# A change to a kernel

A Trainium2 kernel in raw Bass. Each change is traced through the code before it is run; then its result is given, and at the end why.

## The inputs

From the reference program:

~~~python
kernel_name = 'mk_decoder_postln_d2_seqx_r8_7b1a79'
~~~

The reference program's inputs, by name, type and shape:

~~~text
x: float32 [32, 128, 128]
ctx_1024: float32 [32, 77, 128]
fside_Bx16xSxS2_0: float32 [32, 16, 128, 77]
fside_SxS2_0: float32 [128, 77]
mask_BxS2_bf0: bool [32, 77]
L0_attn_wq: float32 [128, 128]
L0_attn_wk: float32 [128, 128]
L0_attn_wv: float32 [128, 128]
L0_attn_wo: float32 [128, 128]
L0_xattn_Wq1: float32 [8, 128, 16]
L0_xattn_Wk1: float32 [8, 128, 16]
L0_xattn_Wv1: float32 [8, 128, 16]
L0_xattn_Wo1: float32 [128, 128]
L0_xattn_Wq2: float32 [8, 128, 16]
L0_xattn_Wk2: float32 [8, 128, 16]
L0_xattn_Wv2: float32 [8, 128, 16]
L0_xattn_Wo2: float32 [128, 128]
L0_xattn_E1: float32 [64, 128]
L0_xattn_D1: float32 [128, 64]
L0_xattn_E2: float32 [64, 128]
L0_xattn_D2: float32 [128, 64]
L0_xattn_g1: float32 [128]
L0_xattn_b1: float32 [128]
L0_xattn_g2: float32 [128]
L0_xattn_b2: float32 [128]
L0_xattn_g3: float32 [128]
L0_xattn_b3: float32 [128]
L0_ffn_router_w: float32 [8, 128]
L0_ffn_router_bias: float32 [8]
L0_ffn_sw1: float32 [128, 256]
L0_ffn_sw3: float32 [128, 256]
L0_ffn_sw2: float32 [256, 128]
L0_ffn_ew1: float32 [8, 128, 128]
L0_ffn_ew2: float32 [8, 128, 128]
L1_attn_ln_w: float32 [128]
L1_attn_ln_b: float32 [128]
L1_attn_W_in: float32 [128, 512]
L1_attn_conv_w: float32 [256, 1, 4]
L1_attn_conv_b: float32 [256]
L1_attn_W_xproj: float32 [256, 40]
L1_attn_W_dt: float32 [8, 256]
L1_attn_b_dt: float32 [256]
L1_attn_A_log: float32 [256, 16]
L1_attn_D_param: float32 [256]
L1_attn_W_out: float32 [256, 128]
L1_xattn_Wq: float32 [128, 128]
L1_xattn_bq: float32 [128]
L1_xattn_Wk: float32 [128, 128]
L1_xattn_bk: float32 [128]
L1_xattn_Wv: float32 [128, 128]
L1_xattn_bv: float32 [128]
L1_xattn_Wo: float32 [128, 128]
L1_xattn_bo: float32 [128]
L1_ffn_gate_W: float32 [8, 128]
L1_ffn_W_gate: float32 [8, 512, 128]
L1_ffn_W_up: float32 [8, 512, 128]
L1_ffn_W_down: float32 [8, 128, 512]
~~~

## The kernel

This version passes the check below. Parts that the changes do not touch are left out, as marked.

~~~python
from contextlib import ExitStack
import concourse.bass as bass
import numpy as np
from concourse import mybir
F32 = mybir.dt.float32
BF16 = mybir.dt.bfloat16
ALU = mybir.AluOpType
ACT = mybir.ActivationFunctionType
AX_X = mybir.AxisListType.X
P = 128
B = 32
D = 128
GB = 4
NG = B // GB
T = GB * P
# ... lines 16 to 41 left out
        ins = nc.vector.bn_stats(ln["st"][:, b, :], src[:, b, :])
    dve.drain()
    for b in range(GB):
        ins = nc.vector.bn_aggr(ln["mv"][:, b, :], ln["st"][:, b, :])
# ... lines 46 to 54 left out
        ins = nc.vector.tensor_scalar(out[:, b, :], src[:, b, :], ln["mv"][:, b, 0:1], ln["rs"][:, b:b + 1],
                                      ALU.subtract, ALU.mult)
# ... lines 57 to 60 left out
        ins = nc.vector.scalar_tensor_tensor(out[:, b, :], src[:, b, :], ln["mv"][:, b, 0:1], ln["rs"][:, b:b + 1].to_broadcast([P, D]),
                                             ALU.subtract, ALU.mult)
# ... lines 63 to 68 left out
def pipeline(eng, slot, shift, n, setup, early, prepare, step, end, second=-1, opened=(), opening={}, at={}):
# ... lines 70 to 103 left out
    with eng.Fori(0, NG // 2 - 1) as k:
        body(k * 2, 0, 2)
        body(k * 2 + 1, 1, 2)
    body(NG - 2, 0, 1)
    body(NG - 1, 1, 0)
def attention(c, tag, cross, W, wsem, wcount, xsem=None, first=None, gate=None):
# ... lines 110 to 113 left out
    UN = 2 * GB
# ... lines 115 to 117 left out
    s = c.sems(tag, "xs xTp xT kp rot q k bd vp v z zv s_ready mx ma d e sm rr ex rTp ptp pt o_ready oT yp yr y2 xw cs cTp cT rc qf bf bl ql pf pw pd hs xTl xL lg la " + LN_SEMS)
# ... lines 119 to 129 left out
    NH = UN - 1
# ... lines 131 to 140 left out
    one = sb("one", [P, 1])
    oT = sb("oT", [D, T])
    Y = sb("Y", [P, GB, D])
    if cross:
        XB = sb("XB", [P, GB, D])
        Cs = sb("Cs", [S2, GB, D])
# ... lines 147 to 151 left out
    def bank(i, rows=P, n=512):
        return PS[0:rows, i, 0:n]
# ... lines 154 to 157 left out
    def schedule(eng, prelude, body):
        prelude()
        if cross and eng is nc.tensor:
            for g in range(NG):
                body(g, g % 2, min(2, NG - 1 - g))
# ... lines 163 to 166 left out
        with eng.Fori(1 if cross else 0, NG // 2 - 1) as i:
            body(i * 2, 0, 2)
            body(i * 2 + 1, 1, 2)
        body(NG - 2, 0, 1)
        body(NG - 1, 1, 0)
    def earlier(g):
        return not isinstance(g, int) or g > 0
    with nc.Block() as block:
        @block.sync
        def _(sp):
            if first is not None:
                first["sp"](sp)
            if cross:
                sp.dma_start(Cs[:, :, :], c.dram["ctx"][:, 0:GB, :]).then_inc(s["cs"], 16)
# ... lines 181 to 184 left out
                for g in range(NG):
                    if g:
                        sp.wait_ge(s["cTp"], g + 1)
                    if g == 1:
                        sp.wait_ge(s["bl"], 16)
# ... lines 190 to 192 left out
                    if g == 0:
                        sp.dma_start(BD[:, 1].rearrange("p g j b k -> p g (j b k)"), c.dram["w5_bcr"]).then_inc(s["bl"], 16)
                        sp.dma_start(QM[:, 1], c.dram["w5_qcr"]).then_inc(s["ql"], 16)
                        sp.wait_ge(s["cTp"], 1)
                    if g + 1 < NG:
                        sp.dma_start(Cs[:, :, :], c.dram["ctx"][:, (g + 1) * GB:(g + 2) * GB, :]).then_inc(s["cs"], 16)
        @block.gpsimd
        def _(pool):
            def rows(g):
                nc.gpsimd.tensor_copy(Xs[:, :, :], group(c, g)).then_inc(s["xs"], 1)
# ... lines 203 to 216 left out
            def keys(g, par):
                if cross:
                    pool.wait_ge(s["k"], g + 1)
                    for gp in range(4):
                        r = slice(32 * gp, 32 * gp + 32)
                        pool.wait_ge(s["bf"], gp + 1)
                        if par == 1:
                            pool.wait_ge(s["bl"], 16)
# ... lines 225 to 231 left out
            def prelude():
                nc.gpsimd.memset(one[:, :], 1.0).then_inc(s["z"], 1)
# ... lines 234 to 236 left out
                rows(0)
# ... lines 238 to 244 left out
                rows(1)
# ... lines 246 to 248 left out
            def body(g, par, left):
                if left and cross:
                    if left == 2:
                        pool.wait_ge(s["xTp"], g + 2)
                        rows(g + 2)
                    keys(g + 1, 1 - par)
                if not cross:
                    if left == 2:
                        pool.wait_ge(s["xTp"], g + 2)
                        rows(g + 2)
# ... lines 259 to 275 left out
                nc.gpsimd.tensor_tensor(rx[:, :, :].rearrange("p b (h d) -> p (b h) d", d=DH), rr[:, :].rearrange("p (m o) -> p m o", o=1).to_broadcast([P, GB * H, DH]),
                                        one[:, :].rearrange("p (m o) -> p m o", o=1).to_broadcast([P, GB * H, DH]), ALU.mult).then_inc(s["ex"], 1)
# ... lines 278 to 283 left out
        def _(act):
            def exps(g, u):
                act.wait_ge(s["d"], g * UN + u + 1)
                nc.scalar.activation(E[:, u % NE], DD[:, u % 2], ACT.Exp, scale=SCALE).then_inc(s["e"], 1)
            def x_transposed(g):
                act.wait_ge(s["xTp"], g + 1)
                nc.scalar.copy(xT[:, :], bank(AUX)).then_inc(s["xT"], 1)
            def values(g, par, at=AUX):
                act.wait_ge(s["vp"], g + 1)
                nc.scalar.copy(V[:, par].rearrange("p m (j c) -> p m j c", c=32 + DH)[:, :, :, 0:DH], bank(at).rearrange("p (m j d) -> p m j d", j=HG, d=DH)).then_inc(s["v"], 1)
            def context(g, at=AUX):
                act.wait_ge(s["cTp"], g + 1)
                nc.scalar.copy(flat(cT[:, :, :]), bank(at, D, GB * S2)).then_inc(s["cT"], 1)
# ... lines 297 to 300 left out
            def logit_rows(g):
                act.wait_ge(s["xTl"], g + 1)
                nc.scalar.copy(xT[:, :], bank(AUX)).then_inc(s["xL"], 1)
# ... lines 304 to 314 left out
            def slot(g, u, left):
                act.wait_ge(s["ptp"], g * UN + u + 1)
                act.wait_ge(s["o_ready"], g * GB + u // 2)
                nc.scalar.copy(PT[:, u % NP], PS[0:KL, 4:6, :].rearrange("p i (h q) -> p (i h) q", q=P)).then_inc(s["pt"], 1)
                if u + 1 < UN or left:
# ... lines 320 to 323 left out
                    else:
                        act.wait_ge(s["hs"], g * NH + (max(u - 2, 1) if u else -1))
                    exps(g + (u + 1) // UN, (u + 1) % UN)
            def prelude():
# ... lines 328 to 331 left out
                if cross:
                    act.wait_ge(wsem, wcount)
                    nc.scalar.copy(QM[:, 0].rearrange("p g (b q) -> p g b q", b=GB), W["qc"][:, :, :].rearrange("p g (o q) -> p g o q", o=1).to_broadcast([D, 4, GB, P])).then_inc(s["qf"], 1)
# ... lines 335 to 344 left out
                exps(0, 0)
                act.wait_ge(s["ptp"], 1)
                nc.scalar.copy(PT[:, 0], PS[0:KL, 4:6, :].rearrange("p i (h q) -> p (i h) q", q=P)).then_inc(s["pt"], 1)
                exps(0, 1)
                x_transposed(1)
            def body(g, par, left):
# ... lines 351 to 365 left out
                nc.scalar.copy(rT[:, :], bank(AUX)).then_inc(s["rc"], 1)
# ... lines 367 to 372 left out
        def _(dve):
# ... lines 374 to 385 left out
            def sums(g, u):
# ... lines 387 to 389 left out
                else:
                    dve.wait_ge(s["hs"], g * NH + u + 1)
# ... lines 392 to 475 left out
        def _(pe):
# ... lines 477 to 481 left out
            def transpose_context(g, at=AUX):
# ... lines 483 to 485 left out
                for b in range(GB):
                    ins = nc.tensor.transpose(PS[0:D, at, b * S2:(b + 1) * S2], Cs[:, b, :], c.identf[0:S2, 0:S2])
# ... lines 488 to 511 left out
            def logits(g):
                pe.wait_ge(s["xL"], g + 1)
                for b in range(GB):
                    ins = nc.tensor.matmul(PS[:, AUX, b * EXPERTS:(b + 1) * EXPERTS], xT[:, b * P:(b + 1) * P], gate["w"][:, :], start=True, stop=True)
# ... lines 516 to 560 left out
            def first_projections():
                pe.wait_ge(wsem, wcount)
                if cross:
                    pe.wait_ge(gate["sem"], gate["count"])
# ... lines 565 to 636 left out
def linear_attention_block(c, W, wsem, wcount, out):
# ... lines 638 to 643 left out
    NI = NG // LANES
# ... lines 645 to 649 left out
    class Lane:
        def __init__(self, i):
# ... lines 652 to 658 left out
            self.Cs = sb("Cs", [S2, GB, D])
# ... lines 660 to 671 left out
        def bank(self, k, r=P):
            return PS[0:r, 2 * self.i + k, :]
# ... lines 674 to 687 left out
    ATTEND = {"y_T": -1.2, "y_copy": -0.9, "queries": 0.4, "keys": 1.25, "max_q": 2.5, "max_k": 2.55, "exp_q": 2.8, "exp_k": 3.25, "v": 3.4,
              "values": 5.5, "sums": 5, "pk": 6.2, "soft_T": 6.3, "soft_copy": 7.2, "products": 6.3, "diagonal": 6.6, "outputs": 7.2,
              "reshape": 8.8, "projection": 9.4, "stats": 9.6, "rstd": 10.6, "norm": 11}
    LAST = {"y_T": 25.1, "y_copy": 26.3, "hidden": 26.8, "silu": 27.3, "mlp": 29.1, "stats": 30, "rstd": 31.2, "norm": 31.8, "gain": 33.3,
# ... lines 692 to 704 left out
    with nc.Block() as block:
        @block.sync
        def _(sp):
            for g in range(NI):
                for L in lanes:
# ... lines 710 to 712 left out
                    sp.dma_start(L.Cs[:, :, :], c.dram["ctx"][:, n:n + GB, :]).then_inc(L.s["cs"], 16)
        @block.gpsimd
        def _(pool):
# ... lines 716 to 721 left out
            def rstd(k):
# ... lines 723 to 741 left out
            run(setup, {"pk": keys, "rstd": rstd}, {"rstd": rstd(3), "outer_rstd": rstd(4)}, [(16, shifted)])
        @block.scalar
        def _(act):
            def setup():
                act.wait_ge(wsem, wcount)
                act.wait_ge(wp, 2)
                nc.scalar.copy(M[:, :, :], PS[:, 0, 0:2 * D].rearrange("p (i d) -> p i d", i=2)).then_inc(ws, 1)
            def context(L, g):
                act.wait_ge(L.s["cTp"], g + 1)
                nc.scalar.copy(flat(L.cT[:, :, :]), L.bank(1)[:, 0:GB * S2]).then_inc(L.s["cT"], 1)
            def y_transposed(k):
                def stage(L, g):
                    act.wait_ge(L.s["yTp"], g * 3 + k)
                    if k == 1:
                        nc.scalar.copy(L.YT[:, :].rearrange("p (b w a) -> p b w a", b=GB, w=W8), L.bank(0).rearrange("p (b a w) -> p b w a", b=GB, w=W8)).then_inc(L.s["yT"], 1)
                    elif k == 2:
                        nc.scalar.activation(L.YT[:, :].rearrange("p (b w a) -> p b w a", b=GB, w=W8), L.bank(0).rearrange("p (b a w) -> p b w a", b=GB, w=W8),
                                             ACT.Identity, scale=W["g1"][:, 0:1], bias=W["b1"][:, 0:1]).then_inc(L.s["yT"], 1)
                        nc.scalar.activation(L.hs[:, :], L.bank(0), ACT.Identity, scale=W["g1"][:, 0:1], bias=W["b1"][:, 0:1]).then_inc(L.s["yN"], 1)
                    else:
                        nc.scalar.activation(L.YT[:, :], L.bank(0), ACT.Identity, scale=W["g2"][:, 0:1], bias=W["b2"][:, 0:1]).then_inc(L.s["yT"], 1)
                return stage
            def values(k):
                def stage(L, g):
                    act.wait_ge(L.s["v"], g * 2 + k)
                    nc.scalar.copy(flat(L.V[0:KL[k], :, :]), L.bank(1, KL[k])).then_inc(L.s["vs"], 1)
                return stage
            def exps(k, i):
                def stage(L, g):
                    n = P if i == 0 else KL[k]
                    act.wait_ge(L.s["d"], g * 4 + (2 * k + i - 1))
                    nc.scalar.activation(flat(L.E[0:n, i]), flat(L.DD[0:n, i]), ACT.Exp, scale=DH ** -0.25).then_inc(L.s["e"], 1)
                return stage
            def softmax_transposed(k):
                def stage(L, g):
                    act.wait_ge(L.s["sTp"], g * 2 + k)
                    nc.scalar.copy(L.sT[:, :], L.bank(0)).then_inc(L.s["sT"], 1)
# ... lines 779 to 782 left out
            def norm(k):
                def stage(L, g):
# ... lines 785 to 787 left out
                    for b in range(GB):
                        ins = nc.scalar.activation(L.N[:, b, :], L.part(0 if k == 3 else 1, slice(0, P), b), ACT.Identity, scale=L.rs[:, b:b + 1], bias=L.nb[:, b:b + 1])
                    ins.then_inc(L.s["n"], 1)
                return stage
            def outer_norm(L, g):
                act.wait_ge(L.s["nb"], g * 4 + 4)
                for b in range(GB):
                    ins = nc.scalar.activation(rows_of(L, g)[:, b, :], L.N[:, b, :], ACT.Identity, scale=L.rs[:, b:b + 1], bias=L.nb[:, b:b + 1])
                ins.then_inc(L.s["x"], 1)
            run(setup, {"y_copy": y_transposed, "exp_q": lambda k: exps(k, 0), "exp_k": lambda k: exps(k, 1), "values": values, "soft_copy": softmax_transposed, "norm": norm},
                {"y_copy": y_transposed(3), "silu": hidden, "norm": norm(3), "outer_norm": outer_norm}, [(-0.5, context)])
        @block.vector
        def _(dve):
# ... lines 801 to 842 left out
            def stats(k):
# ... lines 844 to 858 left out
            run(lambda: dve.wait_ge(wsem, wcount),
                {"max_q": lambda k: less_max(k, 0), "max_k": lambda k: less_max(k, 1), "sums": sums, "diagonal": diagonal, "reshape": reshape, "stats": stats},
                {"stats": stats(3), "gain": gain})
        @block.tensor
        def _(pe):
            def transposes(L, k, src, done, rows=P):
                for b in range(GB):
                    ins = nc.tensor.transpose(L.part(k, slice(0, P), b, rows), src[0:rows, b, :], c.identf[0:rows, 0:rows])
                ins.then_inc(L.s[done], 1)
            def context(L, g):
# ... lines 869 to 871 left out
                transposes(L, 1, L.Cs, "cTp", S2)
# ... lines 873 to 927 left out
            def projection(k):
                def stage(L, g):
                    pe.wait_ge(L.s["tt"], g * 2 + k)
                    halves = [slice(64 * hl, 64 * hl + 64) for hl in (0, 1)]
                    for b in range(GB):
# ... lines 933 to 937 left out
                        for w in (0, 1):
                            rows = L.TT[:, w, 4 * b:4 * b + 4, :].rearrange("p f a -> p (f a)")
                            for hl, half in enumerate(halves):
                                ins = nc.tensor.matmul(L.part(1, half, b), rows, W[f"wo{k}"][:, hl, w, :], start=False, stop=(w == 1))
# ... lines 942 to 960 left out
            pe.wait_ge(lanes[-1].s["z2"], NG // len(lanes))
# ... lines 962 to 983 left out
def routed_ffn(c, W, wsem, wcount):
# ... lines 985 to 987 left out
    SLOT = {"stats": 0, "rstd": 0, "norm": 1, "gate": 2, "other": 2, "product": 2, "activate": 3, "route1": 3, "route2": 5, "route3": 6, "route4": 6,
            "shared": 6, "start": 7, "x_T": 5, "x_copy": 7, "rows": 6}
    s = c.sems("f_", "xs xTp xT lg h1 h3 ex sg h t y0 acc0 ep ge ey acc x " + LN_SEMS)
# ... lines 991 to 1004 left out
    G = sb("G", [P, 2, T])
    Acc = sb("Acc", [P, 2, GB, D])
    ln = c.ln
    bank = lambda i, r=P: PS[0:r, i, :]
# ... lines 1009 to 1012 left out
    def pool_program(pool, opening, at):
        def rows(g, par):
            if not isinstance(g, int) or g > 0:
                pool.wait_ge(s["xTp"], g)
            nc.gpsimd.tensor_copy(Xs[:, :, :], group(c, g)).then_inc(s["xs"], 1)
        def rstd(g, par):
            ln_rstd(pool, nc, ln, s, g + 1)
        pipeline(pool, SLOT, SH, NE, lambda: None, {"rows": rows}, {}, lambda g, par, e, left: None, {"rstd": rstd}, opening=opening, at=at)
    def act_program(act, opening, at):
        def x_copy(g, par):
            act.wait_ge(s["xTp"], g + 1)
            nc.scalar.copy(xT[:, par, :], bank(0)).then_inc(s["xT"], 1)
        def activate(g, par):
            act.wait_ge(s["lg"], g + 1)
            nc.scalar.activation(el[:, :, :].rearrange("p b e -> p (b e)"), PS[:, 1, 0:GB * NE], ACT.Exp, scale=-1.0).then_inc(s["ex"], 1)
# ... lines 1028 to 1035 left out
    def dve_program(dve, opening, at):
# ... lines 1037 to 1067 left out
        def product(g, par):
            dve.wait_ge(s["sg"], g + 1)
            dve.wait_ge(s["h3"], g + 1)
            nc.vector.tensor_tensor(hs[:, :, :], PS[:, 0:2, :], sg[:, :, :], ALU.mult).then_inc(s["h"], 1)
        def start(g, par):
            dve.wait_ge(s["y0"], g + 1)
            nc.vector.tensor_tensor(flat(Acc[:, par]), bank(2), flat(group(c, g)), ALU.add).then_inc(s["acc0"], 1)
        def step(g, par, e, left):
            dve.wait_ge(s["ey"], g * NE + e + 1)
            dve.wait_ge(s["acc0"] if e == 0 else s["acc"], g + 1 if e == 0 else g * NE + e)
            for b in range(GB):
                ins = nc.vector.scalar_tensor_tensor(Acc[:, par, b, :], PS[:, 4 + e % 2, b * D:(b + 1) * D], comb[:, par, b, e:e + 1], Acc[:, par, b, :], ALU.mult, ALU.add)
            ins.then_inc(s["acc"], 1)
        def stats(g, par):
            dve.wait_ge(s["acc"], g * NE + NE)
            ln_stats(dve, nc, Acc[:, par], ln, s, g + 1)
        def norm(g, par):
            ln_apply(dve, nc, group(c, g), Acc[:, par], ln, s, g + 1, s["x"])
        pipeline(dve, SLOT, SH, NE, lambda: dve.wait_ge(wsem, wcount), {},
                 {"product": product, "route1": route(1), "route2": route(2), "route3": route(3), "route4": route(4), "start": start}, step,
                 {"stats": stats, "norm": norm}, opening=opening, at=at)
    def pe_program(pe, opening, at):
# ... lines 1090 to 1096 left out
        def gate(g, par):
# ... lines 1098 to 1101 left out
            if not isinstance(g, int) or g > 0:
                pe.wait_ge(s["acc0"], g)
# ... lines 1104 to 1109 left out
                ins = nc.tensor.matmul(bank(i), W["sw3"][:, i * P:(i + 1) * P], xT[:, par, :], start=True, stop=True)
            ins.then_inc(s["h3"], 1)
        def shared(g, par):
            pe.wait_ge(s["h"], g + 1)
            for b in range(GB):
                for i in range(SC):
                    ins = nc.tensor.matmul(PS[:, 2, b * D:(b + 1) * D], hs[:, i, b * P:(b + 1) * P], W["sw2"][:, i, :], start=(i == 0), stop=(i == SC - 1))
            ins.then_inc(s["y0"], 1)
        def hidden(g, par, e):
            if not first(g, e):
                pe.wait_ge(s["ge"], g * NE + e - 1)
            nc.tensor.matmul(bank(6 + e % 2), W["ew1"][:, e, :], xT[:, par, :], start=True, stop=True).then_inc(s["ep"], 1)
        def step(g, par, e, left):
            if isinstance(g, int) and g == 0 and e == 0:
                hidden(0, 0, 0)
                hidden(0, 0, 1)
            pe.wait_ge(s["ge"], g * NE + e + 1)
            if not first(g, e):
                pe.wait_ge(s["acc"], g * NE + e - 1)
            for b in range(GB):
                ins = nc.tensor.matmul(PS[:, 4 + e % 2, b * D:(b + 1) * D], G[:, e % 2, b * P:(b + 1) * P], W["ew2"][:, e, :], start=True, stop=True)
            ins.then_inc(s["ey"], 1)
            if e + 2 < NE:
                hidden(g, par, e + 2)
            elif left:
                hidden(g + 1, 1 - par, e + 2 - NE)
        pipeline(pe, SLOT, SH, NE, lambda: pe.wait_ge(wsem, wcount), {"x_T": transpose}, {"gate": gate, "other": other, "shared": shared}, step, {}, opening=opening, at=at)
    return ctx, s, pool_program, act_program, dve_program, pe_program
# ... lines 1138 to 1145 stand in the diff
                     "dA dBu h hC o yacc y1 yp ng nb tw x " + LN_SEMS + " ist imv ilv irs")
    bs = list(c.sems("m_", " ".join(f"bs{i}" for i in range(RB))).values())
    cr = list(c.sems("m_", " ".join(f"cr{i}" for i in range(RB))).values())
    si = {k: s["i" + k] for k in LN_SEMS.split()}
    ctx = ExitStack()
    sb = lambda n, sh, dt=F32: c.sb("m_" + n, sh, dt, ctx)
    Xn = sb("Xn", [P, GB, D])
    xnT = sb("xnT", [D, GB, DC - 1 + P])
    Wc = sb("Wc", [D, DC, CH * P])
    U2 = sb("U2", [P, 2, CH, T])
    SZ = sb("SZ", [P, 2, CH, T])
    DT = sb("DT", [P, 2, CH, T])
    DU = sb("DU", [P, CH, T])
    Bs, Cs = sb("Bs", [P, RB, T]), sb("Cs", [P, RB, T])
    E1 = sb("E1", [P, CH, T])
    E2 = sb("E2", [P, CH, T])
    L = sb("L", [P, CH, T])
    YG = sb("YG", [P, CH, T])
    xd = sb("xd", [40, T])
    A = sb("A", [P, CH, NS])
    nm, no = sb("nm", [P, 3, GB]), sb("no", [P, 2, GB])
    twice, Dp = sb("twice", [P, P]), sb("Dp", [P, CH, P])
    dA = sb("dA", [P, NA, CH, GB, P])
    hst = sb("h", [P, NH, CH, T])
    hC = sb("hC", [P, NY, CH, T])
    ln, iln = c.ln, {k: (c.sb("m_i" + k, v.shape, F32, ctx) if k not in ("half", "eps") else v) for k, v in c.ln.items()}
    bank = lambda i, r=P: PS[0:r, i, :]
    pair = lambda i: PS[:, i:i + CH, :]
    bl = lambda ap: ap.rearrange("p (b l) -> p b l", b=GB)
    wide = lambda ap: ap.rearrange("p (o t) -> p o t", o=1).to_broadcast([P, CH, T])
# ... lines 1176 to 1185 stand in the diff
                 "dt_b_c": 6.5, "parts": 11.4, "dt0": 7.5, "dt1": 7.6, "dt_bias": 13.1, "exps": 13.2, "logs": 13.3, "corrected0": 10.5, "corrected1": 10.6,
                 "softplus": 11.5, "inputs": 11.6, "z0": 8.5, "z1": 9.5, "z_copy0": 14.4, "z_copy1": 15.4},
             2: {"inner_stats": 3.5, "inner_rstd": 3.6, "inner_norm": 9.6, "xn_T": 10.5, "xn_copy": 16.4, "x0": 11.5, "x1": 12.5, "x2": 13.5, "x3": 14.5, "silus": 19.4,
# ... lines 1189 to 1195 stand in the diff
    def run(setup, step, stages):
        setup()
        due = [(G, step, G // NS, G % NS) for G in range(NG * NS)]
        for name, stage in stages.items():
            for g in range(1) if name == "first_inputs" else range(1 if name in LATER else 0, NG):
                if g or name not in OPEN:
                    at = EARLY[g][name] if name in EARLY.get(g, ()) else g * NS + OWN[name]
                    due.append((at, lambda g, n, stage=stage: stage(g, g % 2), g, 0))
        for _, what, g, n in sorted(due, key=lambda d: d[0]):
            what(g, n)
    def opening(stages):
        return {n: st for n, st in stages.items() if n in OPEN}
    with nc.Block() as block:
        @block.sync
        def _(sp):
            sp.dma_start(Wc[:, :, :], c.dram["w4_cwr"]).then_inc(s["cw"], 16)
            def store(g):
                sp.wait_ge(s["xd"], g + 1)
                if g >= 2:
# ... lines 1215 to 1234 stand in the diff
        def _(pool):
            def setup():
                nc.gpsimd.memset(nm[:, 2, :], -1.0).then_inc(s["mone"], 1)
                nc.gpsimd.memset(xnT[:, :, 0:DC - 1], 0.0).then_inc(s["xp0"], 1)
                nc.gpsimd.memset(dA[:, :, :, :, 0:1], 0.0).then_inc(s["z0"], 1)
                pool.wait_ge(wsem, wcount)
                pool.wait_ge(s["mone"], 1)
                pool.wait_ge(s["xp0"], 1)
            def fold():
                pool.wait_ge(s["cw"], 16)
                nc.gpsimd.tensor_tensor(Wc[:, :, :], Wc[:, :, :], W["win"][:, 0:CH * P].rearrange("p (o e) -> p o e", o=1).to_broadcast([D, DC, CH * P]), ALU.mult).then_inc(s["wc"], 1)
            def inner_norm(g, par):
                if g:
                    pool.wait_ge(s["n"], g)
                ln_rstd(pool, nc, iln, si, g + 1)
                pool.wait_ge(si["rs"], g + 1)
                nc.gpsimd.tensor_tensor(nm[:, 0, :], iln["mv"][:, :, 0], iln["rs"][:, :], ALU.mult).then_inc(s["nm"], 1)
                pool.wait_ge(s["nm"], g * 2 + 1)
                nc.gpsimd.tensor_tensor(nm[:, 1, :], nm[:, 0, :], nm[:, 2, :], ALU.mult).then_inc(s["nm"], 1)
                if g == 0:
                    fold()
            def corrected(part):
                def stage(g, par):
                    if part == 0:
                        pool.wait_ge(s["c1"], g)
                        nc.gpsimd.tensor_tensor(one(E1), one(E1), one(E2), ALU.subtract).then_inc(s["t"], 1)
                    else:
                        pool.wait_ge(s["t"], g * 2 - 1)
                        nc.gpsimd.tensor_tensor(one(L), one(L), one(E1), ALU.add).then_inc(s["t"], 1)
                return stage
            def softplus(g, par):
                pool.wait_ge(s["t"], g * 2)
                nc.gpsimd.tensor_tensor(one(DT[:, par]), one(DT[:, par]), one(L), ALU.add).then_inc(s["dt"], 1)
# ... lines 1268 to 1279 stand in the diff
            def norm(g, par):
                pool.wait_ge(s["mv"], g + 1)
                nc.gpsimd.tensor_tensor(ln["lv"][:, :], ln["mv"][:, :, 1], ln["eps"][:, :], ALU.add).then_inc(s["lv"], 1)
                nc.gpsimd.tensor_tensor(no[:, 0, :], ln["mv"][:, :, 0], nm[:, 2, :], ALU.mult).then_inc(s["ng"], 1)
                pool.wait_ge(s["lv"], g + 1)
                nc.gpsimd.tensor_tensor(ln["rs"][:, :], ln["lv"][:, :], ln["half"][:, :], ALU.pow).then_inc(s["rs"], 1)
                pool.wait_ge(s["rs"], g + 1)
                pool.wait_ge(s["ng"], g + 1)
                nc.gpsimd.tensor_tensor(no[:, 1, :], no[:, 0, :], ln["rs"][:, :], ALU.mult).then_inc(s["nb"], 1)
            stages = {"inner_rstd": inner_norm, "corrected0": corrected(0), "corrected1": corrected(1), "softplus": softplus, "inputs": inputs, "rstd": norm}
            setup()
            routed_pool(pool, opening(stages), OPEN)
            run(lambda: None, step, stages)
        @block.scalar
        def _(act):
            def setup():
                act.wait_ge(wsem, wcount)
                act.wait_ge(s["xp0"], 1)
                act.wait_ge(s["z0"], 1)
                nc.scalar.activation(A[:, :, :], W["alog"][:, :, :], ACT.Exp).then_inc(s["A"], 1)
                act.wait_ge(s["A"], 1)
                nc.scalar.activation(A[:, :, :], A[:, :, :], ACT.Copy, scale=-1.0).then_inc(s["A"], 1)
                act.wait_ge(s["A"], 2)
                for ch in range(CH):
                    nc.scalar.activation(Dp[:, ch, :], c.identf[:, :], ACT.Copy, scale=W["dp"][:, ch:ch + 1]).then_inc(s["tw"], 1)
                nc.scalar.activation(twice[:, :], c.identf[:, :], ACT.Copy, scale=2.0).then_inc(s["tw"], 1)
            def inner_norm(g, par):
# ... lines 1307 to 1309 left out
                for b in range(GB):
                    ins = nc.scalar.activation(Xn[:, b, :], X[:, g * GB + b, :], ACT.Identity, scale=iln["rs"][:, b:b + 1], bias=nm[:, 1, b:b + 1])
                ins.then_inc(s["n"], 1)
            def normalised(g, par):
                act.wait_ge(s["xnp"], g + 1)
                nc.scalar.activation(xnT[:, :, DC - 1:DC - 1 + P], bl(bank(0)), ACT.Identity, scale=W["lnw"][:, 0:1], bias=W["lnb"][:, 0:1]).then_inc(s["xnT"], 1)
            def z_copied(ch):
                def stage(g, par):
                    act.wait_ge(s["z"], g * CH + ch + 1)
                    if g >= 2:
                        act.wait_ge(s["y1"], g - 1)
                    nc.scalar.copy(SZ[:, par, ch, :], bank(0)).then_inc(s["zc"], 1)
# ... lines 1322 to 1325 left out
            def silus(g, par):
                if g >= 2:
                    act.wait_ge(s["yacc"], (g - 2) * NS + 1)
                for k, ch in enumerate((1, 0)):
                    act.wait_ge(s["xpc"], g * CH + k + 1)
                    nc.scalar.activation(U2[:, par, ch, :], aux(g, ch), ACT.Silu, bias=W["cb"][:, ch:ch + 1]).then_inc(s["u"], 1)
                if g:
                    gates(g - 1)
                    nc.scalar.preload_act_table_set("natural_log_exp_and_others")
            def last_gates(g, par):
                if g == NG - 1:
                    gates(g)
            def parts(g, par):
                act.wait_ge(s["bcp"], g + 1)
                if g:
                    act.wait_ge(s["bcs"], 16 * g)
                nc.scalar.copy(xd[:, :], bank(0, 40)).then_inc(s["xd"], 1)
            def step_sizes(g, par):
                if g:
                    act.wait_ge(s["dt"], g)
                for ch in range(CH):
                    act.wait_ge(s["dv"], g * CH + ch + 1)
                    nc.scalar.activation(DT[:, par, ch, :], aux(g, ch), ACT.Relu, bias=W["bdt"][:, ch:ch + 1])
                    nc.scalar.activation(L[:, ch, :], aux(g, ch), ACT.Abs, bias=W["bdt"][:, ch:ch + 1]).then_inc(s["ab"], 1)
            def exps(g, par):
                if g == 0:
                    nc.scalar.preload_act_table_set("natural_log_exp_and_others")
                act.wait_ge(s["ab"], g * CH + CH)
                nc.scalar.activation(E1[:, :, :], L[:, :, :], ACT.Exp, scale=-1.0).then_inc(s["e"], 1)
                act.wait_ge(s["e"], g + 1)
                nc.scalar.activation(E2[:, :, :], E1[:, :, :], ACT.Copy, bias=1.0).then_inc(s["w"], 1)
            def logs(g, par):
                act.wait_ge(s["w"], g + 1)
                nc.scalar.activation(L[:, :, :], E2[:, :, :], ACT.Ln).then_inc(s["l"], 1)
                if g:
                    act.wait_ge(s["l"], g + 1)
# ... lines 1362 to 1379 stand in the diff
                    ins = nc.scalar.activation(X[:, g * GB + b, :], PS[:, 7, b * D:(b + 1) * D], ACT.Identity, scale=ln["rs"][:, b:b + 1], bias=no[:, 1, b:b + 1])
                ins.then_inc(s["x"], 1)
            stages = {"inner_norm": inner_norm, "xn_copy": normalised, "silus": silus, "parts": parts, "dt_bias": step_sizes, "exps": exps, "logs": logs,
                      "z_copy0": z_copied(0), "z_copy1": z_copied(1), "staged": staged, "silu_z": last_gates, "norm": norm}
            setup()
            routed_act(act, opening(stages), OPEN)
            run(lambda: None, step, stages)
        @block.vector
        def _(dve):
            def setup():
                dve.wait_ge(wsem, wcount)
                dve.wait_ge(s["z0"], 1)
            def stats(g, par):
                if g == 0:
                    dve.wait_ge(before["x"], 1)
                else:
                    dve.wait_ge(s["nm"], g * 2)
                ln_stats(dve, nc, group(c, g), iln, si, g + 1)
            def first_inputs(g, par):
                dve.wait_ge(s["w"], 1)
                nc.vector.scalar_tensor_tensor(one(E1), one(E2), -1.0, one(E1), ALU.add, ALU.subtract).then_inc(s["o"], 1)
                dve.wait_ge(s["o"], 1)
                dve.wait_ge(s["l"], 1)
                nc.vector.tensor_tensor(one(L), one(L), one(E1), ALU.subtract).then_inc(s["o"], 1)
# ... lines 1404 to 1429 stand in the diff
                nc.vector.tensor_tensor(YG[:, :, :], pair(YB), SZ[:, par], ALU.mult).then_inc(s["y1"], 1)
            def out_stats(g, par):
                dve.wait_ge(s["yp"], g + 1)
                ln_stats(dve, nc, bl(bank(7)), ln, s, g + 1)
            stages = {"inner_stats": stats, "first_inputs": first_inputs, "gate": gate, "stats": out_stats}
            setup()
            routed_dve(dve, opening(stages), OPEN)
            run(lambda: dve.wait_ge(before["x"], NG), step, stages)
        @block.tensor
        def _(pe):
            def setup():
                pe.wait_ge(s["tw"], CH + 1)
                pe.wait_ge(before["acc0"], NG)
                pe.wait_ge(before["acc"], NG * NR)
            def transposed(g, par):
                if g == 0:
                    pe.wait_ge(before["h"], NG)
                pe.wait_ge(s["n"], g + 1)
                if g:
                    pe.wait_ge(s["zc"], g * CH)
                for b in range(GB):
                    ins = nc.tensor.transpose(PS[:, 0, b * P:(b + 1) * P], Xn[:, b, :], c.identf[:, :])
                ins.then_inc(s["xnp"], 1)
            def project_z(ch):
                def stage(g, par):
                    if ch == 0:
                        pe.wait_ge(s["ab"], g * CH + CH)
                    else:
                        pe.wait_ge(s["zc"], g * CH + 1)
                    nc.tensor.matmul(bank(0), W["win"][:, (CH + ch) * P:(CH + ch + 1) * P], xnT[:, :, DC - 1:DC - 1 + P], start=True, stop=True).then_inc(s["z"], 1)
                return stage
            def project_x(ch, half):
                def stage(g, par):
                    if ch == 1 and half == 0:
                        pe.wait_ge(s["wc"], 1)
                        pe.wait_ge(s["xnT"], g + 1)
                    if ch == 0 and half == 0 and g:
# ... lines 1467 to 1469 left out
                    for k in (2 * half, 2 * half + 1):
                        ins = nc.tensor.matmul(aux(g, ch), Wc[:, k, ch * P:(ch + 1) * P], xnT[:, :, k:k + P], start=(k == 0), stop=(k == DC - 1))
# ... lines 1472 to 1474 left out
            def dt_b_c(g, par):
                pe.wait_ge(s["u"], g * CH + CH)
                for ch in range(CH):
                    ins = nc.tensor.matmul(bank(0, 40), W["wxb"][:, ch, :], U2[:, par, ch, :], start=(ch == 0), stop=(ch == CH - 1))
                ins.then_inc(s["bcp"], 1)
            def step_sizes(ch):
                def stage(g, par):
                    pe.wait_ge(s["xd"], g + 1)
                    nc.tensor.matmul(aux(g, ch), W["wdt"][32:40, ch * P:(ch + 1) * P], xd[32:40, :], start=True, stop=True).then_inc(s["dv"], 1)
                return stage
            def step(g, n):
                G = g * NS + n
                if n == 0:
                    if g:
                        pe.wait_ge(s["y1"], g)
                    for ch in range(CH):
                        nc.tensor.matmul(bank(YB + ch), Dp[:, ch, :], U2[:, g % 2, ch, :], start=True, stop=False)
                pe.wait_ge(s["hC"], G + 1)
                for ch in range(CH):
                    ins = nc.tensor.matmul(bank(YB + ch), c.identf[:, :], hC[:, G % NY, ch, :], start=False, stop=(n == NS - 1))
                ins.then_inc(s["yacc"], 1)
            def output(half):
                def stage(g, par):
                    if half == 0:
                        pe.wait_ge(s["y1"], g + 1)
                        pe.wait_ge(s["ab"], CH * (min(g + 2, NG - 1) + 1))
                        if g:
                            pe.wait_ge(s["x"], g)
                    for b in (2 * half, 2 * half + 1):
                        nc.tensor.matmul(PS[:, 7, b * D:(b + 1) * D], twice[:, :], X[:, g * GB + b, :], start=True, stop=False)
                        for ch in range(CH):
                            ins = nc.tensor.matmul(PS[:, 7, b * D:(b + 1) * D], YG[:, ch, b * P:(b + 1) * P], W["wout"][:, ch, :], start=False, stop=(ch == CH - 1))
# ... lines 1507 to 1509 left out
            stages = {"xn_T": transposed, "x0": project_x(1, 0), "x1": project_x(1, 1), "x2": project_x(0, 0), "x3": project_x(0, 1), "dt_b_c": dt_b_c,
                      "dt0": step_sizes(0), "dt1": step_sizes(1), "z0": project_z(0), "z1": project_z(1), "output0": output(0), "output1": output(1)}
# ... lines 1512 to 1520 left out
def sinkhorn_ffn(c, W, wsem, wcount, out):
# ... lines 1522 to 1527 left out
    RB, RG, RW, RY = 4, 8, 6, 8
# ... lines 1529 to 1532 left out
    GATE, UP, XTB, YB = (0, 1), (2, 3), (4, 5), (6, 7)
# ... lines 1534 to 1539 left out
    yl = list(c.sems("e_", " ".join(f"l{i}" for i in range(RB))).values())
# ... lines 1541 to 1573 left out
    Y1 = sb("Y1", [P, RB, 2, GB, D])
# ... lines 1575 to 1579 left out
    bank = lambda i, r=P: PS[0:r, i, :]
    rows = lambda ap: ap.rearrange("p (b o) -> p b o", o=1).to_broadcast([P, B, NE])
# ... lines 1582 to 1587 left out
    with nc.Block() as block:
        @block.sync
        def _(sp):
# ... lines 1591 to 1606 left out
            def expert_rows(g):
                if g >= RB:
                    sp.wait_ge(s["a2"], g - RB + 1)
                for k in (0, 1):
                    r0 = P * (RY + k * B + g * GB)
                    sp.dma_start(Y1[:, g % RB, k], YD[r0:r0 + P * GB, :].rearrange("(b p) d -> p b d", p=P)).then_inc(yl[g % RB], 16)
            for g in range(RB):
                expert_rows(g)
            for g in range(NG):
                if g + RB < NG:
                    expert_rows(g + RB)
                sp.wait_ge(s["x"], g + 1)
                sp.dma_start(out[g * GB:(g + 1) * GB, :, :].rearrange("b p d -> p b d"), group(c, g)).then_inc(s["out"], 16)
            sp.wait_ge(s["out"], 16 * NG)
        @block.gpsimd
        def _(pool):
# ... lines 1623 to 1641 left out
            for g in range(NG):
# ... lines 1643 to 1654 left out
        def _(act):
            act.wait_ge(wsem, wcount)
            act.wait_ge(s["xTp"], 1)
            nc.scalar.copy(XL[:, 0], bank(TRP)).then_inc(s["xL"], 1)
            nc.scalar.preload_act_table_set("natural_log_exp_and_others")
            for h, bs in enumerate(HALVES):
                act.wait_ge(s["rd"], h + 1)
                nc.scalar.activation(E[:, bs, :], LA[:, bs, :], ACT.Exp).then_inc(s["re"], 1)
# ... lines 1663 to 1665 left out
            nc.scalar.activation(E[:, :, :], LA[:, :, :], ACT.Exp).then_inc(s["ce"], 1)
            act.wait_ge(s["ct"], 1)
            nc.scalar.activation(cl[:, :], PS[:, SINK, 0:NE], ACT.Ln).then_inc(s["cl"], 1)
            for n, run in enumerate(RUNS):
                act.wait_ge(s["ca"], n + 1)
                for bs in HALVES:
                    nc.scalar.activation(E[:, bs, :], LA[:, bs, :], ACT.Exp).then_inc(s["re"], 1)
# ... lines 1673 to 1677 left out
            nc.scalar.activation(E[:, :, :], LA[:, :, :], ACT.Exp).then_inc(s["re"], 1)
# ... lines 1679 to 1685 left out
            def weighted(g):
                act.wait_ge(yl[g % RB], 32 * (g // RB + 1))
                for b in range(GB):
                    ins = nc.scalar.activation(Y1[:, g % RB, 1, b, :], Y1[:, g % RB, 1, b, :], ACT.Copy, scale=E[:, g * GB + b, 1:2])
                ins.then_inc(s["z2"], 1)
            def normalised(g):
                act.wait_ge(s["nm"], 2 * g + 2)
                for b in range(GB):
                    ins = nc.scalar.activation(X[:, g * GB + b, :], Acc[g % 3][:, b, :], ACT.Identity, scale=tail[:, g % 2, 0, b:b + 1], bias=tail[:, g % 2, 1, b:b + 1])
                ins.then_inc(s["x"], 1)
            weighted(0)
            for g in range(NG):
                if g + 1 < NG:
# ... lines 1699 to 1701 left out
        def _(dve):
# ... lines 1703 to 1706 left out
            for h, bs in enumerate(HALVES):
                nc.vector.tensor_reduce(rm[:, bs], LA[:, bs, :], AX_X, ALU.max).then_inc(s["rm"], 1)
                dve.wait_ge(s["rm"], h + 1)
                nc.vector.tensor_tensor(LA[:, bs, :], LA[:, bs, :], half_rows(rm[:, bs]), ALU.subtract).then_inc(s["rd"], 1)
            for h, bs in enumerate(HALVES):
                dve.wait_ge(s["re"], h + 1)
                nc.vector.tensor_reduce(rs[:, bs], E[:, bs, :], AX_X, ALU.add).then_inc(s["rs"], 1)
            dve.wait_ge(s["rl"], 1)
            nc.vector.tensor_tensor(LA[:, :, :], LA[:, :, :], rows(rl[:, :]), ALU.subtract).then_inc(s["ra"], 1)
# ... lines 1716 to 1728 left out
            for n, run in enumerate(RUNS):
                for k in run:
                    start, end = k == run[0], k == run[-1]
                    if start:
                        for h, bs in enumerate(HALVES):
                            dve.wait_ge(s["re"], 2 * n + h + 3)
                            nc.vector.tensor_reduce(rs[:, bs], E[:, bs, :], AX_X, ALU.add).then_inc(s["rs"], 1)
# ... lines 1736 to 1741 left out
                    nc.vector.tensor_tensor(E[:, :, :], E[:, :, :], rows(ri[:, :]), ALU.mult).then_inc(s["en"], 1)
# ... lines 1743 to 1761 left out
                nc.vector.tensor_tensor(LA[:, :, :], LA[:, :, :], rows(rl[:, :]), ALU.add).then_inc(s["ra"], 1)
# ... lines 1763 to 1819 left out
            def product(i):
                dve.wait_ge(s["gu"], 2 * i + 2)
                dve.wait_ge(s["sg"], i + 1)
                if i >= 2:
                    dve.wait_ge(s["y"], i - 1)
                nc.vector.tensor_tensor(HT[:, i % 2, :], bank(UP[i % 2]), Sg[:, i % 2, :], ALU.mult).then_inc(s["h"], 1)
            def y_copy(i):
# ... lines 1827 to 1829 left out
                nc.vector.tensor_copy(Yo[:, i % RY, :], PS[:, YB[i % 2], 0:D]).then_inc(s["yc"], 1)
            for i in range(NT + 3):
# ... lines 1832 to 1835 left out
                if 0 <= i - 1 < NT:
                    product(i - 1)
            for g in range(NG):
                acc = Acc[g % 3]
                dve.wait_ge(yl[g % RB], 32 * (g // RB + 1))
                if g >= 3:
                    dve.wait_ge(s["x"], g - 2)
                for b in range(GB):
                    n = g * GB + b
                    ins = nc.vector.scalar_tensor_tensor(acc[:, b, :], Y1[:, g % RB, 0, b, :], E[:, n, 0:1], X[:, n, :], ALU.mult, ALU.add)
# ... lines 1846 to 1848 left out
                nc.vector.tensor_tensor(flat(acc), flat(acc), flat(Y1[:, g % RB, 1]), ALU.add).then_inc(s["a2"], 1)
# ... lines 1850 to 1852 left out
                ln_stats(dve, nc, acc, {"st": ln["st"], "mv": mv[:, g % 2]}, sl, g + 1)
        @block.tensor
        def _(pe):
# ... lines 1856 to 1902 left out
            def down(i, e):
# ... lines 1904 to 1906 left out
                for f in range(FC):
                    ins = nc.tensor.matmul(PS[:, YB[i % 2], 0:D], HT[:, i % 2, f * P:(f + 1) * P], W["wd"][:, bass.ds(e * FC + f, 1), :].rearrange("p o d -> p (o d)"), start=(f == 0), stop=(f == FC - 1))
# ... lines 1909 to 1937 left out
def program(nc, dram, out):
    ctx = ExitStack()
    with ctx:
# ... lines 1941 to 1948 left out
        rows = P * (2 * B + 8)
        c.PAD = nc.dram_tensor("key_padding", (B, S2), F32).ap()
        c.BCD = nc.dram_tensor("state_rows", (2, 32, T), F32).ap()
        c.XD, c.YD = (nc.dram_tensor(n, (rows, D), F32).ap() for n in ("token_rows", "expert_rows"))
# ... lines 1953 to 1991 left out
        if UPTO >= 2:
            for ph in range(2, UPTO + 1):
                if ph == 4:
                    state_space(c, Ws[4], sem[4], count[4], Ws[3], sem[3], count[3])
                elif ph == 5:
                    attention(c, "k_", True, Ws[5], sem[5], count[5], gate={"w": Ws[6]["gw"], "sem": sem[6], "count": count[6]})
# ... lines 1998 to 2006 left out
def layout(a):
# ... lines 2008 to 2050 left out
    ch = lambda m: m.reshape(2, P, -1).transpose(1, 0, 2)
# ... lines 2052 to 2055 left out
    w["w4_cb"], w["w4_bdt"], w["w4_dp"] = (ch(a["L1_attn_" + n])[:, :, 0] for n in ("conv_b", "b_dt", "D_param"))
    w["w4_alog"], w["w4_wout"] = ch(a["L1_attn_A_log"]), ch(a["L1_attn_W_out"])
    wx = ch(a["L1_attn_W_xproj"])
# ... lines 2059 to 2072 left out
    w["w6_wgu"] = np.stack([a["L1_ffn_W_" + n].transpose(0, 2, 1) for n in ("gate", "up")], 2)
# ... lines 2074 to 2079 left out
def kernel(**inputs):
    import concourse.bacc as _bacc
    from concourse.bass_utils import run_bass_kernel_spmd as _run
    a = {k: np.asarray(v) for k, v in inputs.items()}
# ... lines 2084 to 2095 left out
~~~

## The check

Each version is built for the chip and then run in the instruction-level simulator with its race detector on. The run must end, and the outputs must be finite and agree with the reference within bounds. A version can fail by a data race, a semaphore race, a deadlock, NaN or inf, wrong values, a read of memory that it has not written, or a refusal by the build. The simulator fills memory that was never written with NaN and refuses most reads of bytes that still belong to an earlier tile.

## Change 1, to the kernel above

~~~diff
--- before.py
+++ after.py
@@ -1138,8 +1138,8 @@
 def state_space(c, W, wsem, wcount, Wr, rsem, rcount):
     nc, X, PS = c.nc, c.X, c.PS
     CH, NS, DC = 2, 16, 4
-    NH, NY, NA, RB = 5, 2, 4, 4
-    IN, YB = (3, 1), 5
+    NH, NY, NA, RB = 4, 2, 4, 4
+    IN, DBU, YB = 1, 3, 5
     routed_ctx, before, routed_pool, routed_act, routed_dve, routed_pe = routed_ffn(c, Wr, rsem, rcount)
     NR = 8
     s = c.sems("m_", "A cw wc xp0 z0 mone nm n xnp xnT xpc z zc sz u xd bcp bcs dv ab e w l c1 t dt du dup "
@@ -1176,10 +1176,10 @@
     one = lambda ap: ap.rearrange("p c t -> p (c t)")
     OPEN = {"inner_stats": 4, "inner_rstd": 6, "inner_norm": 7, "xn_T": 7, "xn_copy": 7, "x0": 7, "x1": 8, "x2": 8, "x3": 8, "silus": 9, "dt_b_c": 9, "parts": 10,
             "dt0": 10, "dt1": 10, "dt_bias": 14, "exps": 16, "logs": 17}
-    OWN = {"inner_stats": -28.5, "inner_rstd": -28.4, "inner_norm": -23.5, "xn_T": -25.5, "xn_copy": -19.6, "x0": -23.5, "x1": -22.5, "x2": -21.5, "x3": -20.5,
-           "silus": -16.6, "dt_b_c": -18.5, "parts": -14.6, "dt0": -15.5, "dt1": -15.4, "dt_bias": -10.5, "exps": -9.5, "logs": -8.5,
-           "corrected0": -12.5, "corrected1": -11.5, "softplus": -9.5, "inputs": -7.5, "z0": -11.5, "z1": -10.5, "z_copy0": -6.4, "z_copy1": -5.4,
-           "staged": -0.5, "gate": 17.5, "output0": 17.6, "output1": 18.6, "stats": 21.5, "rstd": 21.6, "norm": 26.5, "silu_z": 16.5}
+    OWN = {"inner_stats": -25.5, "inner_rstd": -25.4, "inner_norm": -20.5, "xn_T": -22.5, "xn_copy": -16.6, "x0": -20.5, "x1": -19.5, "x2": -18.5, "x3": -17.5,
+           "silus": -13.6, "dt_b_c": -15.5, "parts": -11.6, "dt0": -12.5, "dt1": -12.4, "dt_bias": -7.5, "exps": -6.5, "logs": -5.5,
+           "corrected0": -8.5, "corrected1": -7.5, "softplus": -6.5, "inputs": -5.5, "z0": -8.5, "z1": -7.5, "z_copy0": -3.4, "z_copy1": -2.4,
+           "staged": 1.5, "gate": 17.5, "output0": 17.6, "output1": 18.6, "stats": 21.5, "rstd": 21.6, "norm": 26.5, "silu_z": 16.5}
     EARLY = {0: {"first_inputs": -1, "z0": -1, "z1": 0.5, "z_copy0": 1.4, "z_copy1": 2.4,
                  "output0": 20.6, "output1": 21.6, "stats": 23.5, "rstd": 23.6, "norm": 28.5},
              1: {"inner_stats": 0.5, "inner_rstd": 0.4, "inner_norm": 4.4, "xn_T": 1.5, "xn_copy": 6.4, "x0": 2.5, "x1": 2.6, "x2": 3.5, "x3": 4.5, "silus": 9.4,
@@ -1189,7 +1189,7 @@
                  "dt_b_c": 16.5, "parts": 21.4, "dt0": 18.5, "dt1": 18.6, "dt_bias": 23.5, "exps": 24.5, "logs": 25.5, "corrected0": 22.5, "corrected1": 23.5,
                  "softplus": 24.5, "inputs": 25.5, "z0": 20.5, "z1": 21.8, "z_copy0": 26.4, "z_copy1": 27.4}}
     LATE = 2
-    STORE = [16] + [g * NS + 9 for g in range(1, NG - 1)]
+    STORE = [16] + [g * NS + 11 for g in range(1, NG - 1)]
     LATER = ("corrected0", "corrected1", "softplus", "inputs", "staged")
     def aux(g, ch):
         return bank((1 if g == 0 else 7, 0)[ch])
@@ -1215,20 +1215,22 @@
                     for ready in bs + cr:
                         sp.wait_ge(ready, 16 * (g - 1) * NS // RB)
                 sp.dma_start(c.BCD[g % 2], xd[0:32, :]).then_inc(s["bcs"], 16)
-            def rows(G, j, ring, ready, freed):
+            def rows(G, j, ring, ready):
                 g, n = G // NS, G % NS
                 if n == 0:
                     sp.wait_ge(s["bcs"], 16 * (g + 1))
-                if G >= RB:
-                    sp.wait_ge(freed, G - RB + 1)
+                if G >= RB and j == 0:
+                    sp.wait_ge(s["dBu"], CH * (G - RB + 1))
+                if G >= RB and j == 1:
+                    sp.wait_ge(s["hC"], G - RB + 1)
                 src = c.BCD[g % 2].rearrange("(o j n) t -> j n o t", o=1, n=NS)[j, n]
                 sp.dma_start(ring[:, G % RB], src.to_broadcast([P, T])).then_inc(ready[G % RB], 16)
             store(0)
             for G in range(NG * NS + LATE):
                 if G < NG * NS:
-                    rows(G, 0, Bs, bs, s["dBu"])
+                    rows(G, 0, Bs, bs)
                 if G >= LATE:
-                    rows(G - LATE, 1, Cs, cr, s["hC"])
+                    rows(G - LATE, 1, Cs, cr)
                 if G + 1 in STORE:
                     store(STORE.index(G + 1) + 1)
         @block.gpsimd
@@ -1268,12 +1270,12 @@
             def inputs(g, par):
                 pool.wait_ge(s["dt"], g + 1)
                 if g > 1:
-                    pool.wait_ge(s["dup"], g)
+                    pool.wait_ge(s["dup"], CH * g)
                 nc.gpsimd.tensor_tensor(one(DU), one(DT[:, par]), one(U2[:, par]), ALU.mult).then_inc(s["du"], 1)
             def step(g, n):
                 G = g * NS + n
                 pool.wait_ge(cr[G % RB], 16 * (G // RB + 1))
-                pool.wait_ge(s["h"], G + 1)
+                pool.wait_ge(s["h"], CH * (G + 1))
                 if G >= NY:
                     pool.wait_ge(s["yacc"], G - NY + 1)
                 nc.gpsimd.tensor_tensor(hC[:, G % NY], hst[:, G % NH], wide(Cs[:, G % RB, :]), ALU.mult).then_inc(s["hC"], 1)
@@ -1362,18 +1364,17 @@
                     nc.scalar.activation(E2[:, :, :], E2[:, :, :], ACT.Copy, bias=-1.0).then_inc(s["c1"], 1)
             def staged(g, par):
                 act.wait_ge(s["du"], g)
-                if g >= 2:
-                    act.wait_ge(s["dBu"], (g - 1) * NS)
-                nc.scalar.copy(pair(IN[par]), DU[:, :, :]).then_inc(s["dup"], 1)
+                for ch in range(CH):
+                    act.wait_ge(s["dBu"], CH * (g * NS - 1) + ch + 1)
+                    nc.scalar.copy(bank(IN + ch), DU[:, ch, :]).then_inc(s["dup"], 1)
             def step(g, n):
                 G = g * NS + n
                 if n == 0:
                     act.wait_ge(s["dt"], g + 1)
-                if G >= NA:
-                    act.wait_ge(s["h"], G - NA + 1)
                 for ch in range(CH):
-                    ins = nc.scalar.activation(dA[:, G % NA, ch, :, 1:P], bl(DT[:, g % 2, ch, :])[:, :, 1:P], ACT.Exp, scale=A[:, ch, n:n + 1])
-                ins.then_inc(s["dA"], 1)
+                    if G >= NA:
+                        act.wait_ge(s["h"], CH * (G - NA) + ch + 1)
+                    nc.scalar.activation(dA[:, G % NA, ch, :, 1:P], bl(DT[:, g % 2, ch, :])[:, :, 1:P], ACT.Exp, scale=A[:, ch, n:n + 1]).then_inc(s["dA"], 1)
             def norm(g, par):
                 act.wait_ge(s["nb"], g + 1)
                 for b in range(GB):
@@ -1404,26 +1405,25 @@
                 dve.wait_ge(s["o"], 2)
                 nc.vector.tensor_tensor(one(DT[:, 0]), one(DT[:, 0]), one(L), ALU.add).then_inc(s["dt"], 1)
                 dve.wait_ge(s["dt"], 1)
-                dve.wait_ge(before["acc"], NG * NR)
-                dve.wait_ge(s["u"], CH)
-                nc.vector.tensor_tensor(pair(IN[0]), DT[:, 0], U2[:, 0], ALU.mult).then_inc(s["dup"], 1)
-            def product(G):
-                g, n = G // NS, G % NS
-                if n == 0:
-                    dve.wait_ge(s["dup"], g + 1)
-                dve.wait_ge(bs[G % RB], 16 * (G // RB + 1))
-                if G >= NH:
-                    dve.wait_ge(s["hC"], G - NH + 1)
-                nc.vector.tensor_tensor(hst[:, G % NH], pair(IN[g % 2]), wide(Bs[:, G % RB, :]), ALU.mult).then_inc(s["dBu"], 1)
+                dve.wait_ge(before["acc0"], NG)
+                for ch in range(CH):
+                    nc.vector.tensor_tensor(bank(IN + ch), DT[:, 0, ch, :], U2[:, 0, ch, :], ALU.mult).then_inc(s["dup"], 1)
             def step(g, n):
                 G = g * NS + n
-                if G == 0:
-                    product(0)
-                if G + 1 < NG * NS:
-                    product(G + 1)
-                dve.wait_ge(s["dBu"], G + 1)
-                dve.wait_ge(s["dA"], G + 1)
-                nc.vector.tensor_tensor_scan(one(hst[:, G % NH]), dA[:, G % NA].rearrange("p c b l -> p (c b l)"), one(hst[:, G % NH]), 0.0, ALU.mult, ALU.add).then_inc(s["h"], 1)
+                for ch in range(CH):
+                    if n == 0:
+                        dve.wait_ge(s["dup"], CH * g + ch + 1)
+                    if ch == 0:
+                        dve.wait_ge(bs[G % RB], 16 * (G // RB + 1))
+                    if G:
+                        dve.wait_ge(s["h"], CH * (G - 1) + ch + 1)
+                    nc.vector.tensor_tensor(bank(DBU + ch), bank(IN + ch), Bs[:, G % RB, :], ALU.mult).then_inc(s["dBu"], 1)
+                for ch in range(CH):
+                    dve.wait_ge(s["dBu"], CH * G + ch + 1)
+                    dve.wait_ge(s["dA"], CH * G + ch + 1)
+                    if G >= NH and ch == 0:
+                        dve.wait_ge(s["hC"], G - NH + 1)
+                    nc.vector.tensor_tensor_scan(hst[:, G % NH, ch, :], dA[:, G % NA, ch].rearrange("p b l -> p (b l)"), bank(DBU + ch), 0.0, ALU.mult, ALU.add).then_inc(s["h"], 1)
             def gate(g, par):
                 dve.wait_ge(s["yacc"], g * NS + NS)
                 dve.wait_ge(s["sz"], g + 1)
~~~

### Trace

**Step 1. The diff, in order.**
- Constants: `NH` 5→4. `IN` (3, 1)→1, so inputs sit in banks 1 and 2. New `DBU` = 3 (banks 3, 4). `YB` stays 5 (banks 5, 6).
- `OWN`: group preparation stages move about 3 steps later (`dt0` -15.5→-12.5, `dt_bias` -10.5→-7.5), `corrected0/1` 4 later, `inputs` and `staged` 2 later. `gate`, `output0`, `output1`, `stats`, `norm` unchanged.
- `STORE`: g*16+9 → g*16+11.
- `rows`: the `freed` argument goes; `Bs` waits on `dBu` at CH·(G-3), `Cs` on `hC` at G-3.
- Pool: `dup` threshold CH·g; `h` threshold CH·(G+1).
- ACT: `staged` copies per channel with a `dBu` wait; `dA` increments per channel.
- DVE: `first_inputs` writes banks 1, 2 and waits `acc0` in place of `acc` and `u`; `product` is removed; `step` multiplies into PSUM banks 3, 4 and scans from there into `hst`.

**Step 2. Operand legality.** `tensor_tensor(bank(DBU + ch), bank(IN + ch), Bs[...])` has one PSUM input and an fp32 PSUM output. The scan takes `dA` from SBUF and `bank(DBU + ch)` from PSUM. The Trainium skill's PSUM page allows a VectorE instruction at most one tensor input from PSUM; both keep to that. Each operand is 512 fp32, one bank. The scan's output [P, 512] matches the flattened `dA`. Legal.

**Step 3. Does `first_inputs` overwrite banks still in use?** Bank 1 is `aux(0, 0)`, read by ACT before `ab`. `exps(0)` waits `ab` 2, then gives `e` and `w`; `first_inputs` waits `w` 1. Bank 2 held the routed `y0`, read by `start`, which increments `acc0`; the wait is for NG. The removed `u` wait: `u` 2 → `dt_b_c` → `bcp` → `parts` → `xd` → `dv` → `ab` → `w`, so `U2[:, 0]` is complete. Banks 3 and 4: DVE's `run` opens with `before["x"]` at NG, behind every routed `acc`, so the last expert read of bank 4 is over, and the last shared-expert products that fed `acc0` too. These accesses are ordered.

**Step 4. The new DVE chain.** G=0: `dup` 1 and 2 come from `first_inputs`; products give `dBu` 1, 2; scans wait `dBu` 1, 2 and `dA` 1, 2; `h` reaches 2. G=1: the product for ch 0 waits `h` 1, the earlier scan of bank 3, and ch 1 waits `h` 2 for bank 4. G=4: the scan into slot 0 waits `hC` 1, pool's read of slot 0. Channel 1 follows that wait on the same queue. Pool at G waits `h` 2(G+1), both channels. ACT at G=4 waits `h` 1 for channel 0, the scan of `dA` slot 0. Consistent.

**Step 5. `Bs`, `staged`, `DU`.** `Bs` slot 0 is refilled at G=4 after `dBu` 2, both channels read. `staged(1)` waits `dBu` 2·15+1=31 and 32, the products of G=15, before overwriting banks 1 and 2. DVE's G=16 product waits `dup` 3 and 4. `inputs(2)` waits `dup` 4, both copies of `DU`. The increments by DVE and ACT on `dup` are ordered by `dBu` 31. No race here.

**Step 6. `STORE`.** `store(2)` comes at G=26 on SP; it needs `xd` 3 from `parts(2)` at 21.4. `store(3)` comes at G=42, with `parts(3)` at 48-11.6=36.4. `parts(3)` needs `bcs` 48, given by `store(2)`. SP's lead of `RB` = 4 slots does not block it.

**Step 7. Do the moved stages still precede their consumers on each in-order queue?** `corrected0(3)` on pool stands at 39.5 and waits for `c1` from ACT `logs(3)` at 42.5. ACT must pass step 42, which needs the scan of step 38, and that needs `hC` of step 34. Pool has issued through 39, so this resolves. PE `z1(3)` at 40.5 waits on `z_copy0(3)` at 44.6; ACT step 44 needs the scan of 40, which PE does not block, since PE has issued step 40. Both keep their slack.

**Step 8. PE `output` against PE `dt0`.** `output(0)` contains `pe.wait_ge(s["ab"], CH * (min(g + 2, NG - 1) + 1))`. `output0` was not moved, while the `dt0` that leads to that `ab` was. Which comes first on PE?

- g=0: `EARLY[0]` puts `output0` at 20.6, waiting `ab` ≥ 6 (groups 0 to 2). `EARLY[2]` puts `dt0` at 18.5 and `dt1` at 18.6. Both precede it, so this passes.
- g=1: `output0` is at 16+17.6=33.6, waiting `ab` ≥ 2·(3+1)=8. `EARLY` has only keys 0, 1, 2, so group 3 uses `OWN`: `dt0` at 48-12.5=35.5 and `dt1` at 35.6.

ACT's `step_sizes` increments `ab` once per channel, twice a group. Values 7 and 8 belong to group 3, and each follows `act.wait_ge(s["dv"], g * CH + ch + 1)`, thus `dv` 7 and 8. Only PE's `step_sizes(ch)` for group 3 increments `dv` that far. Those matmuls stand at 35.5 and 35.6, behind the wait at 33.6 in PE's program.

Before the change, `dt0(3)` stood at 48-15.5=32.5 and `dt1(3)` at 32.6, ahead of 33.6. The 3-step shift reversed the order.

**Step 9. Can anything break the cycle?** `run` sorts `due` by position and emits statically. PE's call to it is among unprinted lines, but its `stages` dict names `dt0`, `dt1` and `output0`, and the table is keyed by them. The `ab` wait is a fixed threshold for g=1, and no other printed instruction increments `ab`. PE is stuck with `ab` at 6. The others then starve: pool needs `yacc` for `hC` two steps on, DVE needs `hC` four steps on, and ACT needs `h`. The same reversal holds for g=2 to 5, where `output0(g)` is at 16g+17.6 and `dt0(g+2)` at 16g+19.5.

**Step 10. Weighing.** The PSUM rearrangement, the per-channel counts and the ring waits hold up to that point. The certain fault is the PE queue at `output0` of group 1: it waits for `ab` 8, whose cause is issued later on the same queue. Steps before 33 show no race or bad read in the printed lines. The forecast is a deadlock on every schedule.

Verdict before the run: it deadlocks (chance of passing: 3 in 100).

### Result

The version deadlocked.

~~~text
DeadlockException: Deadlock detected!
simulate(): machine quiescent with 22 timeline(s) still parked — deadlock:
  core 0 I-10435: parked on SemWait { wait: SyncWait { sync_type: semaphore, id: 150, ant_name: Some("m_ab"), wait_mode: sem_ge_imm, wait_value: Some(8), wait_reg: None }, receive_overhead_ns: 12 }
  core 0 I-5071: parked on SemWait { wait: SyncWait { sync_type: semaphore, id: 160, ant_name: Some("m_dBu"), wait_mode: sem_ge_imm, wait_value: Some(78), wait_reg: None }, receive_overhead_ns: 0 }
  core 0 I-5747: parked on SemWait { wait: SyncWait { sync_type: semaphore, id: 164, ant_name: Some("m_yacc"), wait_mode: sem_ge_imm, wait_value: Some(35), wait_reg: None }, receive_overhead_ns: 35 }
  core 0 I-6745: parked on SemWait { wait: SyncWait { sync_type: semaphore, id: 149, ant_name: Some("m_dv"), wait_mode: sem_ge_imm, wait_value: Some(7), wait_reg: None }, receive_overhead_ns: 8 }
[cut]
~~~

## Trying a fix

Step 8 found it: `m_ab` parked at 8 is `output0` of group 1, and `m_dv` at 7 is ACT waiting for group 3's `dt0`, queued behind it. Moving the whole output chain 3 later restores order; lowering the wait would overwrite bank 7. The message is cut.

~~~diff
--- before.py
+++ after.py
@@ -1180,5 +1180,5 @@
            "silus": -13.6, "dt_b_c": -15.5, "parts": -11.6, "dt0": -12.5, "dt1": -12.4, "dt_bias": -7.5, "exps": -6.5, "logs": -5.5,
            "corrected0": -8.5, "corrected1": -7.5, "softplus": -6.5, "inputs": -5.5, "z0": -8.5, "z1": -7.5, "z_copy0": -3.4, "z_copy1": -2.4,
-           "staged": 1.5, "gate": 17.5, "output0": 17.6, "output1": 18.6, "stats": 21.5, "rstd": 21.6, "norm": 26.5, "silu_z": 16.5}
+           "staged": 1.5, "gate": 17.5, "output0": 20.6, "output1": 21.6, "stats": 24.5, "rstd": 24.6, "norm": 29.5, "silu_z": 16.5}
     EARLY = {0: {"first_inputs": -1, "z0": -1, "z1": 0.5, "z_copy0": 1.4, "z_copy1": 2.4,
                  "output0": 20.6, "output1": 21.6, "stats": 23.5, "rstd": 23.6, "norm": 28.5},
~~~

`output0` of group 1 now stands at 36.6, behind `dt0` and `dt1` of group 3 at 35.5 and 35.6; later groups keep that distance. `norm` moves equally, so `x2` three groups on keeps its position beside it. The likely wait for bank 7 there is in left-out lines. The remaining risk is a cycle or a race beyond step 33 that the first deadlock hid, since `NH` fell to 4 and other stages moved by unequal amounts. Chance of passing: 82 in 100.

The patched version passed the check.

The pass confirms that the cycle is gone and bears out the other hunks only together; the patched version was not run on a chip. The patch cures the fault. It keeps the whole change and gives up the earlier place of the output chain. "later groups keep that distance" fails for groups 6 and 7, whose `ab` wait stays at 16. "`x2` three groups on keeps its position" fails for group 0, whose `norm` stays at 28.5.

## Why change 1 failed

The deciding rule is from the code: a wait must not precede, on its own in-order queue, the instruction its increments depend on. Before the change, the table's positions alone protected these lines: both `dt` matmuls of a group stood just ahead of the `output0` that needed them. A chip would hang too (not run): the cycle of waits lies in the program, and no timing breaks it.

The trace in hindsight. The forecast of a deadlock was right, and Step 8 decided it. Step 9 names a real wait in "DVE needs `hC` four steps on", but not the one that stops DVE: with pool parked at step 36, `hC` is 36, which would let DVE scan through step 39, giving `dBu` at least 80. SP's parked 78 shows an earlier stop, likely `stats` of group 1 (37.5) on `yp`, whose producer is in left-out lines. Step 9 also has ACT starve on `h`, which is false: ACT is parked on `m_dv` in `step_sizes` of group 3 at 48-7.5=40.5, before its step 42 could wait for `h` 77. Step 7 is false of the failing version in "so this resolves": `logs` of group 3 needs `ab` 8, through `exps`, so `corrected0` of group 3 never gets its `c1`. Its "since PE has issued step 40" is false there too: PE stops at 33.6 and reaches neither step 40 nor `z1` of group 3. The reversal for groups 2 to 5 recounts correctly. The patched version's pass settles the open doubts on banks, rings and `STORE` only for the simulator.

To carry over. When a change shifts stage positions in a table that fixes one engine's issue order, recompute for each group every stage whose wait depends, directly or through other engines, on another stage of the same engine where either has moved, and check that the stage it depends on still comes first.
